# Post-attention LayerNorm tail: destination of the Sqrt warm-up activation on ScalarE, and the buffers live around it

A Trainium2 kernel in raw Bass for eight cores, reviewed for correctness before it was run.

## The reference

~~~python
import numpy as np
import jax
import jax.numpy as jnp
def _softmax(x, axis=-1):
    return jax.nn.softmax(x, axis=axis)
def _gelu(x):
    return jax.nn.gelu(x, approximate=True)
def _silu(x):
    return jax.nn.silu(x)
def _sigmoid(x):
    return jax.nn.sigmoid(x)
def _layernorm(x, axis=-1, eps=1e-5):
    m = jnp.mean(x, axis=axis, keepdims=True)
    v = jnp.var(x, axis=axis, keepdims=True)
    return (x - m) / jnp.sqrt(v + eps)
def _scatter_add(tgt, idx, src, axis=0):
    return tgt.at[idx].add(src)
def _segment_sum(src, seg, n):
    return jax.ops.segment_sum(src, seg, n)
kernel_name = 'mk_seq_postln_d1_jaxref_2048_3f3499'
def setup_inputs(seed: int = 0):
    np.random.seed(seed)
    _w = jnp.asarray
    def _L0_attn_setup():
        import jax, jax.numpy as jnp
        import numpy as np
        B, S, E, H, G = (2, 2048, 2048, 16, 4)
        D = E // H
        key = jax.random.key(seed)
        ks = jax.random.split(key, 7)
        scale = 1.0 / np.sqrt(E)
        x = jax.random.normal(ks[0], (B, S, E), dtype=jnp.float32)
        Wq = jax.random.normal(ks[1], (H, E, D), dtype=jnp.float32) * scale
        bq = jax.random.normal(ks[2], (H, D), dtype=jnp.float32) * 0.02
        Wk = jax.random.normal(ks[3], (G, E, D), dtype=jnp.float32) * scale
        bk = jax.random.normal(ks[4], (G, D), dtype=jnp.float32) * 0.02
        Wv = jax.random.normal(ks[5], (G, E, D), dtype=jnp.float32) * scale
        bv = jax.random.normal(ks[6], (G, D), dtype=jnp.float32) * 0.02
        return {'x': x, 'Wq': Wq, 'bq': bq, 'Wk': Wk, 'bk': bk, 'Wv': Wv, 'bv': bv}
    _L0_attn_in = _L0_attn_setup()
    def _L0_ffn_setup():
        import jax, jax.numpy as jnp
        import numpy as np
        D_MODEL = 2048
        HIDDEN = int(2 * D_MODEL * 4 / 3)
        def ternary_quant(w):
            s = jnp.mean(jnp.abs(w))
            q = jnp.clip(jnp.round(w / s), -1.0, 1.0) * s
            return w + jax.lax.stop_gradient(q - w)
        key = jax.random.key(seed)
        k0, k1, k2, k3 = jax.random.split(key, 4)
        x = jax.random.normal(k0, (4, 4096, D_MODEL), dtype=jnp.float32)
        std_in = 1.0 / np.sqrt(D_MODEL)
        std_h = 1.0 / np.sqrt(HIDDEN)
        w1 = jax.random.uniform(k1, (HIDDEN, D_MODEL), jnp.float32, -std_in, std_in)
        w3 = jax.random.uniform(k2, (HIDDEN, D_MODEL), jnp.float32, -std_in, std_in)
        w2 = jax.random.uniform(k3, (D_MODEL, HIDDEN), jnp.float32, -std_h, std_h)
        return {'x': x, 'w1': w1, 'w3': w3, 'w2': w2}
    _L0_ffn_in = _L0_ffn_setup()
    _d = {
        "L0_attn_x": _L0_attn_in["x"],
        "L0_attn_Wq": _L0_attn_in["Wq"],
        "L0_attn_bq": _L0_attn_in["bq"],
        "L0_attn_Wk": _L0_attn_in["Wk"],
        "L0_attn_bk": _L0_attn_in["bk"],
        "L0_attn_Wv": _L0_attn_in["Wv"],
        "L0_attn_bv": _L0_attn_in["bv"],
        "L0_ffn_w1": _L0_ffn_in["w1"],
        "L0_ffn_w3": _L0_ffn_in["w3"],
        "L0_ffn_w2": _L0_ffn_in["w2"],
    }
    _x0 = _d["L0_attn_x"]
    _d["L0_attn_x"] = jax.random.normal(jax.random.fold_in(jax.random.key(seed), 1), (4, 2048, 2048), dtype=_x0.dtype)
    del _x0
    return _d
def reference(L0_attn_x, L0_attn_Wq, L0_attn_bq, L0_attn_Wk, L0_attn_bk, L0_attn_Wv, L0_attn_bv, L0_ffn_w1, L0_ffn_w3, L0_ffn_w2):
    def _L0_attn_ref(x, Wq, bq, Wk, bk, Wv, bv):
        import jax, jax.numpy as jnp
        import numpy as np
        B, S, E, H, G = (2, 2048, 2048, 16, 4)
        D = E // H
        h, e, d = Wq.shape
        g = Wk.shape[0]
        per = h // g
        s = x.shape[1]
        q = jnp.einsum('bse,hed->bhsd', x, Wq) + bq[None, :, None, :]
        kg = jnp.einsum('bse,ged->bgsd', x, Wk) + bk[None, :, None, :]
        vg = jnp.einsum('bse,ged->bgsd', x, Wv) + bv[None, :, None, :]
        k = jnp.repeat(kg, per, axis=1)
        v = jnp.repeat(vg, per, axis=1)
        scores = jnp.einsum('bhqd,bhkd->bhqk', q, k) * (1.0 / np.sqrt(d))
        causal = jnp.triu(jnp.ones((s, s), dtype=bool), k=1)
        scores = jnp.where(causal[None, None, :, :], -jnp.inf, scores)
        attn = jax.nn.softmax(scores, axis=-1)
        out = jnp.einsum('bhqk,bhkd->bhqd', attn, v)
        return out.transpose(0, 2, 1, 3).reshape(x.shape[0], s, h * d)
    def _L0_ffn_ref(x, w1, w3, w2):
        import jax, jax.numpy as jnp
        import numpy as np
        D_MODEL = 2048
        HIDDEN = int(2 * D_MODEL * 4 / 3)
        def ternary_quant(w):
            s = jnp.mean(jnp.abs(w))
            q = jnp.clip(jnp.round(w / s), -1.0, 1.0) * s
            return w + jax.lax.stop_gradient(q - w)
        w1q = ternary_quant(w1)
        w3q = ternary_quant(w3)
        w2q = ternary_quant(w2)
        h1 = jnp.einsum('bsd,hd->bsh', x, w1q)
        h3 = jnp.einsum('bsd,hd->bsh', x, w3q)
        g = jax.nn.silu(h1) * h3
        return jnp.einsum('bsh,dh->bsd', g, w2q)
    x = L0_attn_x
    x = _layernorm(x + _L0_attn_ref(x, L0_attn_Wq, L0_attn_bq, L0_attn_Wk, L0_attn_bk, L0_attn_Wv, L0_attn_bv), axis=-1)
    x = _layernorm(x + _L0_ffn_ref(x, L0_ffn_w1, L0_ffn_w3, L0_ffn_w2), axis=-1)
    return x
~~~

## The kernel before

This version failed with a data race:

~~~text
RaceCondition: Single-core race (core 0)
WRITE(SM_174) without proper synchronization with prior op WRITE(SM_174) which is Activation instruction #235, but this WRITE is only synchronized with Activation instructions through #234.
Prior Instruction I-1436 : ACT Activation out=[dt.float32@SM_174_set+96:[[256, 128], [1, 1]]] in=[dt.float32@CFT_172_set+156:[[160, 128], [1, 1]], 0, 1, 0] func=ActivationFunctionType.Sqrt  update:S[s_act]++1
Current Instruction I-1441 : ACT Activation out=[dt.float32@SM_174_set+96:[[256, 128], [1, 4]]] in=[dt.float32@SM_174_set+25:[[256, 128], [2, 4]], dt.float32@CFT_172_set+156:[[160, 128], [1, 1]], 1, 0] func=ActivationFunctionType.Sqrt  update:S[s_act]++1
~~~

~~~python
import numpy as np
import ml_dtypes
import concourse.bass as bass
import concourse.mybir as mybir
from concourse.bass_utils import run_bass_kernel_spmd
F32 = mybir.dt.float32
BF16 = mybir.dt.bfloat16
AF = mybir.ActivationFunctionType
ALU = mybir.AluOpType
AX = mybir.AxisListType
BB, SS, EE, HH, GG, DD = 4, 2048, 2048, 16, 4, 128
HID, HIDP, NHC, NEC = 5461, 5504, 43, 16
NW2 = 44
CSM = float(np.float32(1.0 / np.sqrt(128.0)))
WCNT = float(np.float32(0.5 / (HID * EE)))
NF = 10
LAG = 2
C_ONE, C_BQ, C_BK, C_OTH, C_EPS = 0, 128, 144, 148, 156
CF = 160
R0, R1, R2, R3, RC = 0, 32768, 98304, 157952, 198912
UNITS = [[(b, 0)] for b in range(8)] + [[(8, 0), (9, 512)], [(10, 0), (11, 512)],
                                        [(12, 0), (13, 256), (14, 512), (15, 640)]]
NU = len(UNITS)
def _own(v, s):
    return 2 * s + (s & 1) if v == 0 else 2 * s + 1 - (s & 1)
class Prog:
    ENG = ("pe", "act", "dve", "pool", "sp")
    def __init__(self, nc):
        self.nc = nc
        self.sem = {}
        self.cnt = {}
        self.seen = {e: {} for e in self.ENG}
        self.todo = {e: [] for e in self.ENG}
        for e in ("pe", "act", "dve", "pool"):
            self.newsem(e)
    def newsem(self, name):
        self.sem[name] = self.nc.alloc_semaphore("s_" + name)
        self.cnt[name] = 0
    def wait(self, eng, after):
        for tok in after:
            if tok is None:
                continue
            name, val = tok
            if self.seen[eng].get(name, 0) < val:
                self.seen[eng][name] = val
                s = self.sem[name]
                self.todo[eng].append(lambda e, s=s, val=val: e.wait_ge(s, val))
    def put(self, eng, fn, after=(), sig=True):
        self.wait(eng, after)
        if not sig:
            self.todo[eng].append(fn)
            return None
        s = self.sem[eng]
        self.cnt[eng] += 1
        self.todo[eng].append(lambda e, fn=fn, s=s: fn(e).then_inc(s, 1))
        return (eng, self.cnt[eng])
    def dma(self, eng, out, in_, name, after=()):
        self.wait(eng, after)
        if name not in self.sem:
            self.newsem(name)
        s = self.sem[name]
        self.cnt[name] += 16
        self.todo[eng].append(lambda e, s=s: e.dma_start(out=out, in_=in_).then_inc(s, 16))
        return (name, self.cnt[name])
    def flush(self, blk):
        def run(eng):
            def body(e):
                for fn in self.todo[eng]:
                    fn(e)
            return body
        blk.sync(run("sp"))
        blk.gpsimd(run("pool"))
        blk.scalar(run("act"))
        blk.vector(run("dve"))
        blk.tensor(run("pe"))
def _build_nc():
    nc = bass.Bass("TRN2", target_bir_lowering=False)
    d_xT = nc.dram_tensor("xT", [4, 128, 8192], F32, kind="ExternalInput").ap()
    d_xq = nc.dram_tensor("xq", [8, 128, EE], F32, kind="ExternalInput").ap()
    d_wq = nc.dram_tensor("wq_sb", [HH, 128, 2048], F32, kind="ExternalInput").ap()
    d_wk = nc.dram_tensor("wk_sb", [GG, 128, 2048], F32, kind="ExternalInput").ap()
    d_wv = nc.dram_tensor("wv_sb", [128, 8192], F32, kind="ExternalInput").ap()
    d_w1 = nc.dram_tensor("w1_sb", [NHC, 128, 2048], F32, kind="ExternalInput").ap()
    d_w3 = nc.dram_tensor("w3_sb", [NHC, 128, 2048], F32, kind="ExternalInput").ap()
    d_w2 = nc.dram_tensor("w2_sb", [NW2, 128, 2048], F32, kind="ExternalInput").ap()
    d_cf = nc.dram_tensor("constf", [128, CF], F32, kind="ExternalInput").ap()
    d_bv = nc.dram_tensor("bvf", [128, 512], F32, kind="ExternalInput").ap()
    d_cb = nc.dram_tensor("constb", [128, 256], BF16, kind="ExternalInput").ap()
    d_out = nc.dram_tensor("out", [8, 128, EE], F32, kind="ExternalOutput").ap()
    d_sp = nc.dram_tensor("x1spill", [8, 128, EE], F32).ap()
    base = (nc.sbuf_base + 31) // 32 * 32
    def at(name, off, n, dt):
        return nc.alloc_sbuf_tensor_at(name, [128, n], dt, offset=base + off)
    X = [at("X%d" % c, (R0, R0 + 16384, R1, R1 + 16384)[c], 8192, BF16) for c in range(4)]
    WK = [at("WK%d" % g, R1 + 32768 + g * 4096, 2048, BF16) for g in range(GG)]
    WV = at("WV", R1 + 49152, 8192, BF16)
    XR = [at("XR%d" % s, R1 + s * 8192, 2048, F32) for s in range(8)]
    KT = [at("KT%d" % g, R2 + g * 4096, 2048, BF16) for g in range(GG)]
    VT = at("VT", R2 + 16384, 16 * 520, BF16)
    QT = [at("QT%d" % i, R2 + 33024 + i * 2048, 1024, BF16) for i in range(3)]
    WQ = [at("WQ%d" % i, R2 + 39168 + i * 4096, 2048, BF16) for i in range(3)]
    PT = [at("PT%d" % i, R2 + 51456 + i * 2048, 1024, BF16) for i in range(4)]
    BV = at("BV", R2 + 51456, 512, F32)
    ST = [at("ST%d" % i, R3 + i * 8192, 2048, F32) for i in range(5)]
    XB = [at("XB%d" % i, R2 + 35072 + i * 4096, 2048, BF16) for i in range(4)]
    XT = at("XT", R0, 16384, BF16)
    s_loc = list(range(8, 17)) + [26, 27, 28] + list(range(17, 25))
    g_loc = [25] + s_loc + list(range(8))
    SILF = [at("SILF%d" % i, R2 + s_loc[i] * 2048, 512, F32) for i in range(2 * NF)]
    G = [at("G%d" % i, R2 + g_loc[i] * 2048 if i < 29 else R1 + (i - 29) * 2048, 1024, BF16)
         for i in range(NHC)]
    QNE = [at("QNE%d" % i, R2 + i * 4096, 2048, BF16) for i in range(4)]
    QNL = [at("QNL%d" % i, R3 + 24576 + i * 4096, 2048, BF16) for i in range(4)]
    W2F = [at("W2F%d" % i, R1 + 28672 + i * 8192, 2048, F32) for i in range(3)]
    W2Q = [at("W2Q%d" % i, R1 + 28672 + 24576 + i * 4096, 2048, BF16) for i in range(3)]
    X2 = [at("X2_%d" % t, R0 + t * 8192 if t < 4 else R3 + (t - 4) * 8192, 2048, F32)
          for t in range(8)]
    CB = at("CB", RC, 256, BF16)
    CFT = at("CFT", RC + 1280, CF, F32)
    ACC = at("ACC", RC + 1920, 3 * 96, F32)
    SM = at("SM", RC + 3072, 256, F32)
    BNS = at("BNS", RC + 4096, 8 * 24, F32)
    RCA = at("RCA", RC + 4864, 128, F32)
    VO = at("VO", RC + 5376, 8 * 520, BF16)
    SIL = [at("SIL%d" % i, RC + 5376 + i * 2048, 512, F32) for i in range(2)]
    psum = nc.alloc_psum_tensor("ps", [128, 4096], F32)
    def bank(i, n=512, off=0):
        return psum[:, i * 512 + off:i * 512 + off + n]
    identb = CB[:, 0:128]
    tri = CB[:, 128:256]
    ones128 = CFT[:, C_ONE:C_ONE + 128]
    def col(t, i, n=1):
        return t[:, i:i + n]
    S_SUM, S_T, S_NT, S_NS = 0, 3, 6, 9
    S_MV, S_RSTD, S_NMR = 24, 48, 56
    S_MV2, S_RSTD2, S_NMR2, S_STD = 64, 80, 88, 96
    p = Prog(nc)
    put, dma = p.put, p.dma
    t_cf = dma("sp", CFT[:], d_cf, "cf")
    t_cb = dma("sp", CB[:], d_cb, "cb")
    t_bv = dma("sp", BV[:], d_bv, "bv")
    CHUNKS = (2, 3, 0, 1)
    t_wk, t_wv, t_x = [None] * GG, [None] * 2, [[None] * 4 for _ in range(4)]
    def load_x(c):
        for qu in range(4):
            t_x[c][qu] = dma("pool", X[c][:, qu * 2048:(qu + 1) * 2048],
                             d_xT[c][:, qu * 2048:(qu + 1) * 2048], "x%d%d" % (c, qu))
    t_wk[0] = dma("pool", WK[0][:], d_wk[0], "wk0")
    load_x(CHUNKS[0])
    for g in range(1, GG):
        t_wk[g] = dma("pool", WK[g][:], d_wk[g], "wk%d" % g)
    for hf in range(2):
        t_wv[hf] = dma("pool", WV[:, hf * 4096:(hf + 1) * 4096],
                       d_wv[:, hf * 4096:(hf + 1) * 4096], "wv%d" % hf)
    for c in CHUNKS[1:]:
        load_x(c)
    t_wq = [None] * HH
    q_done = [None] * HH
    def load_wq(h):
        t_wq[h] = dma("pool", WQ[h % 3][:], d_wq[h], "wq%d" % (h % 3),
                      [q_done[h - 3]] if h >= 3 else [])
    for h in range(3):
        load_wq(h)
    vt4 = VT[:].rearrange("p (k d) -> p k d", d=130)
    t_ones = put("dve", lambda e: e.memset(vt4[:, :, 128:129], 1.0))
    vo4 = VO[:].rearrange("p (k d) -> p k d", d=130)
    NAB = 2 * NHC
    KEEP = 5
    ab_tile = ([("w1", i) for i in range(NHC)] + [("w3", i) for i in range(KEEP, NHC)]
               + [("w3", i) for i in range(KEEP)])
    WT = ([("w1", i) for i in range(NF)] + [("w3", i) for i in range(NF)]
          + [(w, i) for i in range(NF, NHC) for w in ("w1", "w3")])
    NWT = len(WT)
    PRE = 8
    EARLY = [4, 3, 5]
    LATE = [4, 2, 2, 2, 2, 1, 5]
    spq = [("a", j) for j in range(PRE + 48)]
    ja = PRE + 48
    for k in range(NF):
        spq.append(("w", k))
        n = (EARLY + LATE)[k]
        spq += [("a", j) for j in range(ja, ja + n)]
        ja += n
    assert ja == NAB
    NE = len(spq)
    spq += [("w", k) for k in range(NF + KEEP, NWT)]
    sp_slot = [n % 5 if n < NE else (n - NE) % 3 for n in range(len(spq))]
    sp_at = [0]
    slot_free = [[] for _ in range(5)]
    t_ab, ab_slot = [None] * NAB, [None] * NAB
    t_wt, wt_slot = [None] * NWT, [None] * NWT
    def pump():
        while sp_at[0] < len(spq) and slot_free[sp_slot[sp_at[0]]] is not None:
            kind, i = spq[sp_at[0]]
            s = sp_slot[sp_at[0]]
            sp_at[0] += 1
            w, r = ab_tile[i] if kind == "a" else WT[i]
            t = dma("sp", ST[s][:], (d_w1 if w == "w1" else d_w3)[r], "st%d" % s,
                    slot_free[s] + (t_x[3] if kind == "a" and i == 0 else []))
            slot_free[s] = None
            if kind == "a":
                t_ab[i], ab_slot[i] = t, s
                if i >= NAB - KEEP:
                    k = NF + i - (NAB - KEEP)
                    t_wt[k], wt_slot[k] = t, s
            else:
                t_wt[i], wt_slot[i] = t, s
    ab_done = [[], [], []]
    ab_col = [0, 0, 0]
    def abs_tile(eng, j, parts):
        s = ab_slot[j]
        which = 0 if j < NHC else 1
        n = 2048 // parts
        toks = []
        for k in range(parts):
            a = col(ACC, which * 96 + ab_col[which])
            ab_col[which] += 1
            b = ST[s][:, k * n:(k + 1) * n]
            if eng == "act":
                toks.append(put("act", lambda e, a=a, b=b: e.activation(b, b, AF.Abs, accum_out=a),
                                [t_ab[j]]))
            else:
                toks.append(put("dve", lambda e, a=a, b=b: e.tensor_reduce(
                    a, b, AX.X, ALU.add, apply_absolute_value=True), [t_ab[j]]))
            if k == parts - 1:
                ab_done[which] = ab_done[which] + toks
                if j < NAB - KEEP:
                    slot_free[s] = toks
                    pump()
            yield
    pump()
    ab_next = [0]
    def abs_go(eng, parts):
        j = ab_next[0]
        ab_next[0] += 1
        for _ in abs_tile(eng, j, parts):
            yield
    def drain(gen):
        for _ in gen:
            pass
    bfree = [[] for _ in range(8)]
    u = 0
    kv_done = []
    t_kend, t_vend = [None] * 4, [None] * 4
    for c in CHUNKS:
        for g in range(GG):
            b = u % 8
            u += 1
            p.wait("pe", bfree[b] + [t_wk[g]])
            for ec in range(NEC):
                t = put("pe", lambda e, b=b, g=g, c=c, ec=ec: e.matmul(
                    bank(b), WK[g][:, ec * 128:(ec + 1) * 128], X[c][:, ec * 512:(ec + 1) * 512],
                    start=(ec == 0), stop=(ec == NEC - 1)),
                    [t_x[c][ec // 4]], sig=(ec == NEC - 1))
            t_kend[c] = t
            t = put("dve", lambda e, b=b, g=g, c=c: e.tensor_scalar(
                KT[g][:, c * 512:(c + 1) * 512], bank(b), CFT[:, C_BK + g:C_BK + g + 1], CSM,
                ALU.add, ALU.mult), [t, t_cf])
            bfree[b] = [t]
        bs = [(u + tt) % 8 for tt in range(4)]
        u += 4
        t_pv = [None] * 4
        def v_mm(tt, ecs):
            b = bs[tt]
            for ec in ecs:
                t_pv[tt] = put("pe", lambda e, b=b, c=c, tt=tt, ec=ec: e.matmul(
                    bank(b), X[c][:, ec * 512 + tt * 128:ec * 512 + (tt + 1) * 128],
                    WV[:, ec * 512:(ec + 1) * 512],
                    start=(ec == 0), stop=(ec == NEC - 1)),
                    (bfree[b] if ec == 0 else []) + [t_wv[ec // 8]], sig=(ec == NEC - 1))
        def v_out(tt):
            kb = c * 4 + tt
            t = put("dve", lambda e, b=bs[tt], kb=kb: e.tensor_tensor(
                vt4[:, kb * 4:kb * 4 + 4, 0:128],
                bank(b).rearrange("p (g d) -> p g d", g=4),
                BV[:].rearrange("p (g d) -> p g d", g=4), ALU.add), [t_pv[tt], t_bv])
            bfree[bs[tt]] = [t]
            if kb >= 8:
                t = put("dve", lambda e, kb=kb: e.tensor_scalar(
                    vo4[:, (kb - 8) * 4:(kb - 7) * 4, 0:129], vt4[:, kb * 4:kb * 4 + 4, 0:129],
                    CFT[:, C_OTH + kb - 8:C_OTH + kb - 7], None, ALU.mult), [t, t_ones])
            return t
        if c == CHUNKS[0]:
            for tt in range(4):
                v_mm(tt, range(8))
            for tt in range(4):
                v_mm(tt, range(8, NEC))
        else:
            for tt in range(4):
                v_mm(tt, range(NEC))
        for tt in range(4):
            kv_done = [v_out(tt)]
        t_vend[c] = t_pv[3]
    for _ in range(PRE):
        drain(abs_go("act", 1))
    t_xr = [dma("pool", XR[s][:], d_xq[s], "xr%d" % s,
                [t_vend[3] if s < 4 else t_kend[1] if s < 6 else t_vend[1]]) for s in range(8)]
    q_ready = [[None, None] for _ in range(HH)]
    def q_mm(h, hf, ec, b):
        if ec == 0:
            p.wait("pe", bfree[b] + [t_wq[h]] + (q_free[h] if hf == 0 else []))
        t = put("pe", lambda e: e.matmul(
            bank(b), WQ[h % 3][:, ec * 128:(ec + 1) * 128], X[hf][:, ec * 512:(ec + 1) * 512],
            start=(ec == 0), stop=(ec == NEC - 1)), sig=(ec == NEC - 1))
        if ec == NEC - 1:
            q_pe[(h, hf)] = (t, b)
            if hf == 1:
                q_done[h] = t
    def q_evac(h, hf):
        t, b = q_pe[(h, hf)]
        t = put("dve", lambda e: e.tensor_scalar(
            QT[h % 3][:, hf * 512:(hf + 1) * 512], bank(b), CFT[:, C_BQ + h:C_BQ + h + 1], None,
            ALU.add), [t] + (q_free[h] if hf == 0 else []))
        bfree[b] = [t]
        q_ready[h][hf] = t
    q_pe = {}
    q_free = {h: [] for h in range(HH)}
    for hf in range(2):
        for ec in range(NEC):
            q_mm(0, hf, ec, 7 if hf else 3)
        q_evac(0, hf)
    load_wq(3)
    def o_bank(h, s):
        if h == HH - 1:
            return (4, 4, 4, 7, 5, 5, 6, 6)[s]
        return (4, 4, 4, 5, 5, 5, 6, 6)[s]
    def o_off(h, s):
        return 132 * (s - min(r for r in range(8) if o_bank(h, r) == o_bank(h, s)))
    def oslot(h, s, n=129):
        return bank(o_bank(h, s), n, o_off(h, s))
    O_END = {4: 5, 5: 9, 6: 10, 7: 7}
    NST = HH * NU
    t_sc, t_ex, t_mk, t_av = [None] * NST, [None] * NST, [None] * NST, [None] * NST
    t_orel = {b: list(bfree[b]) for b in (4, 5, 6)}
    t_oall = {}
    def blk_of(b):
        i, typ = divmod(b, 2)
        return i, i + 8 * typ, 1024 - 128 * i
    def scores(gi):
        h, u = divmod(gi, NU)
        s0 = (gi % 2) * 1024
        p.wait("pe", [t_ex[gi - 2]] if gi >= 2 else bfree[0] + bfree[1] + bfree[2] + bfree[3])
        p.wait("pe", q_ready[h] + kv_done)
        for b, off in UNITS[u]:
            i, kb, n = blk_of(b)
            for o in range(0, n, 512):
                m = min(512, n - o)
                last = (b, off) == UNITS[u][-1] and o + 512 >= n
                t = put("pe", lambda e, kb=kb, i=i, o=o, m=m, off=off: e.matmul(
                    psum[:, s0 + off + o:s0 + off + o + m], KT[h // 4][:, kb * 128:(kb + 1) * 128],
                    QT[h % 3][:, i * 128 + o:i * 128 + o + m], start=True, stop=True), sig=last)
        t_sc[gi] = t
    def exps(gi):
        h, u = divmod(gi, NU)
        s0 = (gi % 2) * 1024
        n = {8: 1024, 9: 384, 10: 768}.get(u, 1024 - 128 * (u // 2))
        if u == 9:
            dst = PT[gi % 4][:].rearrange("p (k n) -> p k n", n=512)[:, :, 0:n]
            src = psum[:, s0:s0 + 1024].rearrange("p (k n) -> p k n", n=512)[:, :, 0:n]
        else:
            dst, src = PT[gi % 4][:, 0:n], psum[:, s0:s0 + n]
        t_ex[gi] = put("act", lambda e: e.activation(dst, src, AF.Exp),
                       [t_sc[gi], t_av[gi - 4] if gi >= 4 else None])
    def mask(gi):
        h, u = divmod(gi, NU)
        for b, off in UNITS[u]:
            if b % 2 == 0:
                pt = PT[gi % 4][:, off:off + 128]
                t_mk[gi] = put("dve", lambda e, pt=pt: e.tensor_tensor(pt, pt, tri, ALU.mult),
                               [t_ex[gi], t_cb])
    def av(gi):
        h, u = divmod(gi, NU)
        p.wait("pe", [t_ex[gi]])
        todo = [(b, off, s) for b, off in UNITS[u] for s in range(b // 2 + 1, 8)]
        diag = sorted([(b, off, b // 2) for b, off in UNITS[u]], key=lambda d: 1 - d[0] % 2)
        opened = set()
        for n, (b, off, s) in enumerate(todo + diag):
            i, kb, _ = blk_of(b)
            ob = o_bank(h, s)
            first = b == 0 and ob not in opened
            opened.add(ob)
            waits = [t_mk[gi]] if s == i and b % 2 == 0 else []
            v4, k0 = (vo4, i * 4) if s == i and b % 2 else (vt4, kb * 4)
            if first:
                waits = waits + (t_orel[ob] if ob != 7 else bfree[7])
            t = put("pe", lambda e, s=s, off=off, i=i, v4=v4, k0=k0, first=first, n=n: e.matmul(
                oslot(h, s), PT[gi % 4][:, off + (s - i) * 128:off + (s - i + 1) * 128],
                v4[:, k0 + h // 4, 0:129], start=first, stop=(n == len(todo) + len(diag) - 1),
                skip_group_check=True), waits, sig=(n == len(todo) + len(diag) - 1))
        t_av[gi] = t
        for ob, ue in O_END.items():
            if ue == u:
                t_oall[(h, ob)] = t
        if u == NU - 1 and h + 3 < HH:
            q_free[h + 3] = [t]
    t_res, t_spl = [None] * 8, [None] * 8
    t_bn = {}
    def o_evac(h, ob):
        ss = [s for s in range(8) if o_bank(h, s) == ob]
        n = len(ss)
        sums = psum[:, ob * 512 + 128:ob * 512 + 128 + 132 * (n - 1) + 1:132]
        rc = col(RCA, h * 8 + ss[0], n)
        t = put("dve", lambda e: e.reciprocal(rc, sums), [t_oall[(h, ob)]])
        for s in ss:
            xs = XR[s][:, h * 128:(h + 1) * 128]
            t = put("dve", lambda e, s=s, xs=xs: e.scalar_tensor_tensor(
                xs, oslot(h, s, 128), col(RCA, h * 8 + s), xs, ALU.mult, ALU.add),
                [t, t_xr[s]])
            t_res[s] = t
        t_orel[ob] = [t]
        bfree[ob] = [t]
        if h == HH - 1:
            for s in ss:
                t_spl[s] = dma("pool", d_sp[s], XR[s][:], "spl%d" % s, [t])
    def bnst(s, c):
        t_bn[(s, c)] = put("dve", lambda e: e.bn_stats(
            BNS[:, s * 24 + c * 6:s * 24 + c * 6 + 6], XR[s][:, c * 512:(c + 1) * 512]), [t_res[s]])
    QFILL = ({0: 3, 1: 4, 2: 3, 3: 3, 4: 3}, {6: 5, 7: 5, 8: 6})
    def scale_sum(which):
        a = ACC[:, which * 96:which * 96 + ab_col[which]]
        return put("dve", lambda e: e.reduce_sum(col(SM, S_SUM + which), a, AX.X), ab_done[which])
    def scale_mm(which, t, b):
        return put("pe", lambda e: e.matmul(bank(b, 1), ones128, col(SM, S_SUM + which),
                                            start=True, stop=True), bfree[b] + [t, t_cf])
    def scale_fin(which, t, b):
        put("dve", lambda e: e.tensor_scalar(col(SM, S_T + which), bank(b, 1), WCNT, None, ALU.mult),
            [t], sig=False)
        put("dve", lambda e: e.tensor_scalar(col(SM, S_NT + which), bank(b, 1), -WCNT, None,
                                             ALU.mult), sig=False)
        t = put("dve", lambda e: e.tensor_scalar(col(SM, S_NS + which), bank(b, 1), -2.0 * WCNT, None,
                                                 ALU.mult))
        bfree[b] = [t]
        t_scale[which] = t
    t_scale = [None] * 3
    qn_free = [[] for _ in range(8)]
    t_qn = [None] * NWT
    def qn_at(k):
        return k % 4 if k < NF + KEEP else 4 + (k - NF - KEEP) % 4
    def qn(k):
        return (QNE + QNL)[qn_at(k)]
    def ternary(dst, src, which, after):
        t = put("dve", lambda e: e.tensor_scalar(dst, src, col(SM, S_T + which), None, ALU.is_gt),
                after)
        return put("dve", lambda e: e.scalar_tensor_tensor(
            dst, src, col(SM, S_NT + which), dst, ALU.is_lt, ALU.subtract), [t])
    def quant(k):
        which = 0 if WT[k][0] == "w1" else 1
        s = wt_slot[k]
        if k < 4:
            qn_free[k] = [t_sc[NU * 4 * (k + 1) - 1]]
        if k == NF + KEEP:
            qn_free[4:8] = [slot_free[3], slot_free[3], slot_free[4], slot_free[4]]
        toks = []
        for hf in range(2):
            toks.append(ternary(qn(k)[:, hf * 1024:(hf + 1) * 1024],
                                ST[s][:, hf * 1024:(hf + 1) * 1024], which,
                                qn_free[qn_at(k)] + [t_wt[k], t_scale[which]]))
            if hf == 1:
                slot_free[s] = toks
                t_qn[k] = toks
                pump()
            yield
    def act_steps(h):
        return (1, 4, 6) if h < 12 else (1, 4, 6, 8) if h < 15 else (2, 4)
    def dve_steps(h):
        return (2, 3, 4, 6, 8) if h < 14 else (2, 3, 6, 8) if h < 15 else (4, 5)
    act_bg, dve_bg = [], []
    def step(lst, eng):
        while True:
            if not lst:
                lst.append(abs_go(eng, 2))
            try:
                next(lst[0])
                return
            except StopIteration:
                lst.pop(0)
    def ln_stats(ss):
        for s in ss:
            bnst(s, 3)
        for s in ss:
            t_var[s] = put("dve", lambda e, s=s: e.bn_aggr(
                col(SM, S_MV + 2 * s, 2),
                BNS[:, s * 24:(s + 1) * 24].rearrange("p (c k) -> p c k", k=6)), [t_bn[(s, 3)]])
    def ln_sqrt(mv0, s, n, after):
        mv = SM[:, mv0 + 2 * s:mv0 + 2 * (s + n)].rearrange("p (s k) -> p s k", k=2)
        sd = SM[:, S_STD + s:S_STD + s + n].rearrange("p (s k) -> p s k", k=1)
        return put("act", lambda e: e.activation(sd, mv[:, :, 1:2], AF.Sqrt, bias=col(CFT, C_EPS)),
                   after + [t_cf])
    def ln_rstd(mv0, rstd0, nmr0, s, n, t):
        mv = SM[:, mv0 + 2 * s:mv0 + 2 * (s + n)].rearrange("p (s k) -> p s k", k=2)
        sd, rs, nm = [SM[:, c0 + s:c0 + s + n].rearrange("p (s k) -> p s k", k=1)
                      for c0 in (S_STD, rstd0, nmr0)]
        t = put("dve", lambda e: e.reciprocal(rs, sd), [t])
        return put("dve", lambda e: e.scalar_tensor_tensor(
            nm, mv[:, :, 0:1], -1.0, rs, ALU.mult, ALU.mult), [t])
    def ln_scale(s):
        return ln_rstd(S_MV, S_RSTD, S_NMR, s, 4, ln_sqrt(S_MV, s, 4, t_var[s:s + 4]))
    t_var = [None] * 8
    t_nm = [None] * 8
    t_tr, t_xb = [[None, None] for _ in range(8)], [None] * 8
    t_xt = [[None, None] for _ in range(8)]
    def ln_bf(eng, s):
        after = [t_nm[s], t_av[NST - 1], t_tr[s - 4][1] if s >= 4 else None]
        if eng == "act":
            t_xb[s] = put("act", lambda e: e.activation(
                XB[s % 4][:], XR[s][:], AF.Identity, bias=col(SM, S_NMR + s),
                scale=col(SM, S_RSTD + s)), after)
        else:
            t_xb[s] = put("dve", lambda e: e.tensor_scalar(
                XB[s % 4][:], XR[s][:], col(SM, S_MV + 2 * s), col(SM, S_RSTD + s),
                ALU.subtract, ALU.mult), after)
    TRB = [(0, 1), (4, 7), (2, 3), (0, 1), (0, 1), (2, 3), (0, 1), (2, 3)]
    def ln_tr(s):
        for hf in range(2):
            b = TRB[s][hf]
            pb = bank(b).bitcast(BF16)
            p.wait("pe", bfree[b] + [t_xb[s], t_cb])
            for k_ in range(8):
                ec = hf * 8 + k_
                t = put("pe", lambda e, pb=pb, k_=k_, ec=ec: e.transpose(
                    pb[:, k_ * 128:(k_ + 1) * 128], XB[s % 4][:, ec * 128:(ec + 1) * 128], identb),
                    sig=(k_ == 7))
            t_tr[s][hf] = t
    xt3 = XT[:].rearrange("p (c t) -> p c t", t=1024)
    def ln_out(s):
        for hf in range(2):
            b = TRB[s][hf]
            pb = bank(b).bitcast(BF16).rearrange("p (c t) -> p c t", t=128)
            dst = xt3[:, hf * 8:hf * 8 + 8, s * 128:(s + 1) * 128]
            if hf == 0:
                t = put("dve", lambda e, pb=pb, dst=dst: e.tensor_copy(dst, pb), [t_tr[s][hf]])
            else:
                t = put("act", lambda e, pb=pb, dst=dst: e.activation(dst, pb, AF.Copy), [t_tr[s][hf]])
            bfree[b] = [t]
            t_xt[s][hf] = t
    for gi in range(NST + LAG):
        h, u = divmod(gi, NU)
        last = h == HH - 1
        if gi < NST:
            scores(gi)
        if gi >= LAG:
            av(gi - LAG)
        if gi < NST and not last:
            if h == 11 and u == 0:
                scale_fin(0, scale_mm(0, scale_sum(0), 7), 7)
            for hf in range(2):
                e0 = sum(v for k_, v in QFILL[hf].items() if k_ < u)
                for ec in range(e0, e0 + QFILL[hf].get(u, 0)):
                    q_mm(h + 1, hf, ec, 7)
        if gi < NST:
            exps(gi)
            if u in act_steps(h):
                step(act_bg, "act")
        if NU <= gi < NST and u < 2:
            o_evac(h - 1, 5 + u)
        if gi < NST:
            if not last and u == 5:
                q_evac(h + 1, 0)
            if not last and u == 9:
                q_evac(h + 1, 1)
                if h + 4 < HH:
                    load_wq(h + 4)
            mask(gi)
            if u == 7:
                o_evac(h, 4)
            if not last:
                if h >= 4 and u in (5, 10):
                    bnst((h % 4) * 2 + u // 10, h // 4 - 1)
                if u in dve_steps(h):
                    if h >= 12 and u == 2:
                        dve_bg.append(quant(h - 12))
                    step(dve_bg, "dve")
            elif u in (2, 3):
                bnst(4 + u, 2)
            elif u in dve_steps(h):
                step(dve_bg, "dve")
            elif u == 8:
                ln_stats((0, 1, 2))
            elif u == 9:
                o_evac(h, 7)
            elif u == 10:
                ln_stats((3,))
        if gi == NST - 1:
            while dve_bg:
                try:
                    next(dve_bg[0])
                except StopIteration:
                    dve_bg.pop(0)
            for b in range(4):
                bfree[b] = [t_ex[NST - 2 + b // 2]]
    put("act", lambda e: e.activation(col(SM, S_STD), col(CFT, C_EPS), AF.Sqrt), [t_cf])
    o_evac(HH - 1, 5)
    t = ln_scale(0)
    t_nm[0:4] = [t] * 4
    for s in range(2):
        ln_bf("dve", s)
        ln_bf("act", s + 2)
    o_evac(HH - 1, 6)
    for s in range(4):
        ln_tr(s)
        ln_out(s)
    for _ in range(2):
        drain(abs_go("act", 1))
    ln_stats((4, 5, 6, 7))
    t = ln_scale(4)
    t_nm[4:8] = [t] * 4
    un = [5]
    t_h1, t_h3, t_sil, t_g = {}, {}, {}, {}
    WK_OF = {WT[k]: k for k in range(NWT)}
    def unit(w, hc, hf):
        k = WK_OF[(w, hc)]
        b = un[0] % 8
        un[0] += 1
        p.wait("pe", bfree[b] + t_qn[k] + [x for s in range(4) for x in t_xt[hf * 4 + s]])
        for ec in range(NEC):
            t = put("pe", lambda e, ec=ec: e.matmul(
                bank(b), qn(k)[:, ec * 128:(ec + 1) * 128],
                XT[:, ec * 1024 + hf * 512:ec * 1024 + (hf + 1) * 512],
                start=(ec == 0), stop=(ec == NEC - 1)), sig=(ec == NEC - 1))
        if hf == 1:
            qn_free[qn_at(k)] = [t]
        (t_h1 if w == "w1" else t_h3)[(hc, hf)] = (t, b)
    def sil_of(hc, hf):
        return SILF[2 * hc + hf] if hc < NF else SIL[hf]
    def silu(hc, hf):
        t, b = t_h1[(hc, hf)]
        t = put("act", lambda e: e.activation(sil_of(hc, hf)[:], bank(b), AF.Silu,
                                              scale=col(SM, S_NS)),
                [t, t_scale[0], t_g[(hc - 1, hf)] if hc > NF else None])
        bfree[b] = [t]
        t_sil[(hc, hf)] = t
    def gate(hc, hf):
        t, b = t_h3[(hc, hf)]
        waits = [t, t_sil[(hc, hf)]] + (t_spl if hc == 29 else [])
        t = put("dve", lambda e: e.scalar_tensor_tensor(
            G[hc][:, hf * 512:(hf + 1) * 512], bank(b), col(SM, S_NS + 1), sil_of(hc, hf)[:],
            ALU.mult, ALU.mult), waits)
        bfree[b] = [t]
        t_g[(hc, hf)] = t
    unit("w1", 0, 0)
    unit("w1", 1, 0)
    ln_bf("act", 4)
    ln_bf("act", 5)
    ln_bf("dve", 6)
    ln_bf("dve", 7)
    ln_tr(4)
    ln_tr(5)
    ln_out(4)
    ln_out(5)
    unit("w1", 2, 0)
    ln_tr(6)
    ln_tr(7)
    ln_out(6)
    ln_out(7)
    for _ in range(LATE[0] - 2):
        drain(abs_go("act", 1))
    for k in range(3):
        silu(k, 0)
    for k in range(3):
        unit("w1", k, 1)
        silu(k, 1)
    for k in range(3, NF):
        drain(quant(k))
        if k > 3:
            for _ in range(LATE[k - 3]):
                drain(abs_go("act" if ab_next[0] < NAB - KEEP else "dve", 1))
        for hf in range(2):
            unit("w1", k, hf)
            silu(k, hf)
    assert ab_next[0] == NAB
    b = un[0] % 8
    un[0] += 1
    scale_fin(1, scale_mm(1, scale_sum(1), b), b)
    drain(quant(NF))
    drain(quant(NF + 1))
    t_w2a = [None] * NW2
    w2_free = [[t_spl[s] for s in range(3, 8)] for _ in range(3)]
    w2_n = [0]
    def w2_cols(j):
        return 2048 if j % 11 != 10 else 1536
    def load_w2a(j):
        s, n = w2_n[0] % 3, w2_cols(j)
        w2_n[0] += 1
        t_w2a[j] = (dma("pool", W2F[s][:, 0:n], d_w2[j][:, 0:n], "w2f%d" % s, w2_free[s]), s)
        w2_free[s] = None
    def abs_w2(j):
        (t, s), n = t_w2a[j], w2_cols(j)
        a, bb = ACC[:, 192 + j:193 + j], W2F[s][:, 0:n]
        t = put("act", lambda e: e.activation(bb, bb, AF.Abs, accum_out=a), [t])
        w2_free[s] = [t]
        ab_done[2] = [t]
        ab_col[2] += 1
    t_w2l = [None] * NW2
    def load_w2(j):
        s, n = w2_n[0] % 3, w2_cols(j)
        w2_n[0] += 1
        t_w2l[j] = (dma("pool", W2F[s][:, 0:n], d_w2[j][:, 0:n], "w2f%d" % s, w2_free[s]), s)
        w2_free[s] = None
    w2q_free = [[] for _ in range(3)]
    t_w2q = [None] * NW2
    def quant_w2(j):
        (t, s), n = t_w2l[j], w2_cols(j)
        q = j % 3
        toks = []
        for lo in range(0, n, 1024):
            hi = min(n, lo + 1024)
            toks.append(ternary(W2Q[q][:, lo:hi], W2F[s][:, lo:hi], 2,
                                w2q_free[q] + [t, t_scale[2]]))
        w2_free[s] = toks
        t_w2q[j] = toks
        if j + 3 < NW2:
            load_w2(j + 3)
    for j in range(3):
        load_w2a(j)
    w2a = [0]
    S2_HC = 37
    for hc in range(NHC):
        if hc >= 1:
            for hf in range(2):
                gate(hc - 1, hf)
        if hc >= NF:
            for hf in range(2):
                unit("w1", hc, hf)
                silu(hc, hf)
        for hf in range(2):
            unit("w3", hc, hf)
        if hc < NF:
            drain(quant(NF + hc + 2))
        elif hc + 1 < NHC:
            for w in ("w1", "w3"):
                drain(quant(WK_OF[(w, hc + 1)]))
        if hc >= 5:
            for _ in range(2 if hc % 2 else 1):
                if w2a[0] < NW2:
                    abs_w2(w2a[0])
                    if w2a[0] + 3 < NW2:
                        load_w2a(w2a[0] + 3)
                    w2a[0] += 1
        if hc == S2_HC:
            b = un[0] % 8
            un[0] += 1
            scale_fin(2, scale_mm(2, scale_sum(2), b), b)
            for j in range(3):
                load_w2(j)
        if hc in (S2_HC + 1, S2_HC + 2, S2_HC + 3):
            quant_w2(hc - S2_HC - 1)
    for hf in range(2):
        gate(NHC - 1, hf)
    t_fa = t_h3[(NHC - 1, 1)][0]
    t_gl = [t_g[(NHC - 1, 0)], t_g[(NHC - 1, 1)]]
    t_x1 = []
    for t in range(8):
        tok = dma("sp" if t % 2 else "pool", X2[t][:], d_sp[t], "x1r%d" % t, [t_fa] + t_gl + [t_spl[t]])
        t_x1.append(put("act", lambda e, t=t: e.activation(
            X2[t][:], X2[t][:], AF.Identity, bias=col(SM, S_NMR + t), scale=col(SM, S_RSTD + t)),
            [tok]))
    t_bank = [None] * 8
    def mm2(c, grp, hl, t):
        j = c * 11 + grp
        hc = grp * 4 + hl
        return put("pe", lambda e: e.matmul(
            bank(t), G[hc][:, t * 128:(t + 1) * 128], W2Q[j % 3][:, hl * 512:(hl + 1) * 512],
            start=(hc == 0), stop=(hc == NHC - 1)),
            (bfree[t] if hc == 0 else []) + t_w2q[j], sig=True)
    def x2_evac(c, t):
        xs = X2[t][:, c * 512:(c + 1) * 512]
        tok = put("dve", lambda e: e.scalar_tensor_tensor(
            xs, bank(t), col(SM, S_NS + 2), xs, ALU.mult, ALU.add), [t_bank[t], t_x1[t]])
        bfree[t] = [tok]
        return put("dve", lambda e: e.bn_stats(
            BNS[:, t * 24 + c * 6:t * 24 + c * 6 + 6], xs), [tok])
    def grp_hcs(grp):
        return 4 if grp < 10 else 3
    t_stats, t_std, out_t = [None] * 8, [None] * 8, []
    def ln2_stats(t):
        tok = put("dve", lambda e: e.bn_aggr(
            col(SM, S_MV2 + 2 * t, 2),
            BNS[:, t * 24:(t + 1) * 24].rearrange("p (c k) -> p c k", k=6)), [t_stats[t]])
        t_std[t] = ln_sqrt(S_MV2, t, 1, [tok])
    def ln2_out(t):
        tok = ln_rstd(S_MV2, S_RSTD2, S_NMR2, t, 1, t_std[t])
        for lo, hi in ((0, 2048),) if t < 7 else ((0, 1024), (1024, 2048)):
            xs = X2[t][:, lo:hi]
            if lo:
                to = put("dve", lambda e, xs=xs: e.tensor_scalar(
                    xs, xs, col(SM, S_MV2 + 2 * t), col(SM, S_RSTD2 + t), ALU.subtract, ALU.mult),
                    [tok])
            else:
                to = put("act", lambda e, xs=xs: e.activation(
                    xs, xs, AF.Identity, bias=col(SM, S_NMR2 + t), scale=col(SM, S_RSTD2 + t)), [tok])
            out_t.append(dma("sp", d_out[t][:, lo:hi], xs, "out", [to]))
    for c in range(4):
        tail = 8 if c == 3 else 9
        for grp in range(tail):
            for hl in range(4):
                for t in range(8):
                    tok = mm2(c, grp, hl, t)
            w2q_free[(c * 11 + grp) % 3] = [tok]
            if c * 11 + grp + 3 < NW2:
                quant_w2(c * 11 + grp + 3)
        for t in range(8):
            for grp in range(tail, 11):
                for hl in range(grp_hcs(grp)):
                    tok = mm2(c, grp, hl, t)
            t_bank[t] = tok
        for grp in range(tail, 11):
            w2q_free[(c * 11 + grp) % 3] = [tok]
        for t in range(8):
            t_stats[t] = x2_evac(c, t)
            if c == 3:
                ln2_stats(t)
                if t:
                    ln2_out(t - 1)
        if c == 3:
            ln2_out(7)
        for grp in range(tail, 11):
            if c * 11 + grp + 3 < NW2:
                quant_w2(c * 11 + grp + 3)
    p.wait("sp", [out_t[-1]])
    with nc.Block() as blk:
        p.flush(blk)
    return nc
def _host_shared(Wq, bq, Wk, bk, Wv, bv, w1, w3, w2):
    f32 = np.float32
    wq_sb = np.ascontiguousarray(
        Wq.reshape(HH, NEC, 128, DD).transpose(0, 2, 1, 3).reshape(HH, 128, 2048), dtype=f32)
    wk_sb = np.ascontiguousarray(
        Wk.reshape(GG, NEC, 128, DD).transpose(0, 2, 1, 3).reshape(GG, 128, 2048), dtype=f32)
    wv_cat = np.concatenate([Wv[g] for g in range(GG)], axis=1)
    wv_sb = np.ascontiguousarray(
        wv_cat.reshape(NEC, 128, 512).transpose(1, 0, 2).reshape(128, 8192), dtype=f32)
    def up(w):
        t = np.zeros((EE, HIDP), dtype=f32)
        t[:, :HID] = w.T
        return np.ascontiguousarray(
            t.reshape(NEC, 128, NHC, 128).transpose(2, 1, 0, 3).reshape(NHC, 128, 2048), dtype=f32)
    t = np.zeros((NW2 * 128, EE), dtype=f32)
    t[:HID, :] = w2.T
    w2_sb = np.ascontiguousarray(
        t.reshape(11, 4, 128, 4, 512).transpose(3, 0, 2, 1, 4).reshape(NW2, 128, 2048), dtype=f32)
    constf = np.zeros((128, CF), dtype=f32)
    constf[:, C_ONE:C_ONE + 128] = 1.0
    constf[:, C_BQ:C_BQ + HH] = bq.T
    constf[:, C_BK:C_BK + GG] = bk.T
    constf[:, C_EPS] = 1e-5
    bvf = np.ascontiguousarray(np.broadcast_to(
        np.concatenate([bv[g] for g in range(GG)]).reshape(1, 512), (128, 512)), dtype=f32)
    constb = np.zeros((128, 256), dtype=ml_dtypes.bfloat16)
    constb[:, 0:128] = np.eye(128, dtype=f32).astype(ml_dtypes.bfloat16)
    constb[:, 128:256] = np.triu(np.ones((128, 128), dtype=f32)).astype(ml_dtypes.bfloat16)
    return dict(wq_sb=wq_sb, wk_sb=wk_sb, wv_sb=wv_sb, w1_sb=up(w1), w3_sb=up(w3), w2_sb=w2_sb,
                constb=constb, bvf=bvf), constf
def kernel(L0_attn_x, L0_attn_Wq, L0_attn_bq, L0_attn_Wk, L0_attn_bk,
           L0_attn_Wv, L0_attn_bv, L0_ffn_w1, L0_ffn_w3, L0_ffn_w2):
    x = np.asarray(L0_attn_x, dtype=np.float32)
    shared, constf = _host_shared(
        np.asarray(L0_attn_Wq, dtype=np.float32),
        np.asarray(L0_attn_bq, dtype=np.float32),
        np.asarray(L0_attn_Wk, dtype=np.float32),
        np.asarray(L0_attn_bk, dtype=np.float32),
        np.asarray(L0_attn_Wv, dtype=np.float32),
        np.asarray(L0_attn_bv, dtype=np.float32),
        np.asarray(L0_ffn_w1, dtype=np.float32),
        np.asarray(L0_ffn_w3, dtype=np.float32),
        np.asarray(L0_ffn_w2, dtype=np.float32))
    in_maps = []
    rows_per_core = []
    for c in range(8):
        b, v = divmod(c, 2)
        own = np.concatenate([np.arange(_own(v, s) * 128, (_own(v, s) + 1) * 128) for s in range(8)])
        oth = np.concatenate([np.arange(_own(1 - v, s) * 128, (_own(1 - v, s) + 1) * 128)
                              for s in range(8)])
        rows_per_core.append((b, own))
        xb = x[b]
        m = dict(shared)
        xp = xb[np.concatenate([own, oth])]
        m["xT"] = np.ascontiguousarray(
            xp.reshape(4, 512, NEC, 128).transpose(0, 3, 2, 1).reshape(4, 128, 8192))
        m["xq"] = np.ascontiguousarray(xb[own].reshape(8, 128, EE))
        cf = constf.copy()
        for s in range(8):
            cf[:, C_OTH + s] = 1.0 if _own(1 - v, s) < _own(v, s) else 0.0
        m["constf"] = cf
        in_maps.append(m)
    nc = _build_nc()
    res = run_bass_kernel_spmd(nc, in_maps, core_ids=list(range(8)))
    y = np.empty((BB, SS, EE), dtype=np.float32)
    for c in range(8):
        b, rows = rows_per_core[c]
        y[b][rows] = res.results[c]["out"].reshape(1024, EE)
    return y
~~~

## The change

The kernel runs causal grouped-query attention, a residual LayerNorm, a ternary-weight SwiGLU block and a second LayerNorm on eight cores, in raw Bass with its own token-based semaphores. Right after the last Exp, a throwaway Sqrt on ScalarE brings the Sqrt table in early, so that the first LayerNorm does not wait for the switch. The change sends that throwaway result to SM column 120, which nothing else uses. The real standard-deviation columns starting at `S_STD` are then written only by `ln_sqrt`.

~~~diff
--- before.py
+++ after.py
@@ -587,9 +587,9 @@
                 except StopIteration:
                     dve_bg.pop(0)
             for b in range(4):
                 bfree[b] = [t_ex[NST - 2 + b // 2]]
-    put("act", lambda e: e.activation(col(SM, S_STD), col(CFT, C_EPS), AF.Sqrt), [t_cf])
+    put("act", lambda e: e.activation(col(SM, 120), col(CFT, C_EPS), AF.Sqrt), [t_cf])
     o_evac(HH - 1, 5)
     t = ln_scale(0)
     t_nm[0:4] = [t] * 4
     for s in range(2):
~~~

## The check

The check is the build for the chip, then a run in the instruction-level simulator with its race detector on. The run must end, and the outputs must be finite and agree with the reference within bounds. The ways it can end:

A. it passes
B. a data race: two accesses to the same memory (SBUF, PSUM or DRAM) that nothing orders, a PSUM bank conflict among them
C. a semaphore race: a wait that different increments can meet, or an increment or clear that is not ordered with a wait and can change what the wait sees
D. deadlock or hang: instructions wait on each other for ever, whether the build finds the cycle, the simulator stops, or the run times out
E. NaN or inf turns up in an output or on the way
F. wrong values: finite, but they differ from the reference by more than the check allows
G. a read of memory that was never written or still holds another tile's data, or an access out of bounds
H. the build refuses the kernel: no space, an operand or instruction that the hardware rules do not allow, or a check of the builder such as low-precision accumulation
I. the chip stops the program with an error

## The review, before the run

**The changed line.** The named SM columns end at `S_STD` + 7 = 103. SM has 256 columns, so column 120 is in bounds and has no other reader or writer. `ln_sqrt(S_MV, 0, 4)` is now the first writer of columns 96..99, so the reported write-after-write is gone. The later `ln_sqrt(S_MV2, t, 1)` writes 96+t again. It waits on a DVE `bn_aggr` token, and DVE had waited on the first Sqrt, so that pair is ordered.

The earlier run stopped at this Sqrt. Everything later in time has not been exercised by the detector.

**Checked and found safe**
- PSUM: `bfree[0..3]` hold the last two `t_ex` tokens. Banks 4 to 7 hold `o_evac` tokens, and `ln_tr` and `unit` wait on `bfree[b]`.
- XB over QT/WQ: `ln_bf` waits on `t_av[NST - 1]`, which follows every PE read there.
- XT over X0/X1: `ln_out` waits on a transpose token, later than all Q matmuls.
- QNL over ST3/ST4: `qn_free[4:8]` takes `slot_free[3]` and `slot_free[4]` at k = 15, after quants 10..14 have released them.
- KEEP tiles: their absolute sums run on DVE without overwriting the tile, so the signs survive.
- W2 sums: 50 chances for 44 tiles by hc = 37.
- X2 reload: it waits on `t_fa`, `t_gl` and `t_spl[t]`.
- Ternary signs: `ternary` yields -q, and `S_NS` = -s restores the sign.
- DMA semaphores: the `st`, `wq` and `w2f` slots have one transfer in flight each. `out` is waited on only at its full total.

**XR reused as W2F: the place that deserves the least trust.** XR[s] lies at R1 + 8192·s. `W2F[i]` starts at R1 + 28672 + 8192·i.
- W2F0 is R1+28672..36864: the second half of XR3 and the first half of XR4.
- W2F1 is R1+36864..45056: XR4 and XR5.
- W2F2 is R1+45056..53248: XR5 and XR6.

The first three loads wait only on `w2_free = [[t_spl[s] for s in range(3, 8)] for _ in range(3)]`. Those tokens say that the raw residual has been spilled to DRAM. They do not say that LayerNorm has finished reading XR.

Each spill is issued in `o_evac` after the residual add, before `ln_bf`. Later readers of the same bytes include:
- `ln_bf("act", 3)`, issued after the first `ln_sqrt`;
- `bnst(s, 3)` for s = 4..7 on DVE;
- `ln_bf("act", 4)` and `ln_bf("act", 5)`;
- `ln_bf("dve", 6)`.

None of these tokens reaches the Pool queue before `load_w2a(0)`. The last compute token Pool takes is the DVE end of `o_evac(HH - 1, 6)`. Through DVE that covers ACT only up to the first `ln_sqrt`.

The `load_w2a` calls appear late in the Python source, but Pool has its own instruction stream. After the last spill it has no other work, so it issues them as soon as the spills land. By rough timing, spills 6 and 7 (1 MiB each) finish around 7 µs after `o_evac(15, 6)`. Before `ln_bf` of slot 4, ACT still has its part of four `ln_out` calls, two full abs tiles of about 2 µs each and another Sqrt. The overlap is therefore realistic, and unordered whatever the timing. If the DMA lands first, LayerNorm reads w2 data.

G29 and above reuse XR0..XR3 safely: `gate` also waits on a PE token, and PE waited on `t_xb`. The W2F loads have no such path.

**Lesser doubt.** `gate(1, 0)` overwrites SILF[0], read by `gate(0, 0)` on the same DVE queue. It is a same-engine read followed by a write, and far later in time.

**Deadlock, space, numerics.** Pool and SP issue orders have no cycle. The layout is unchanged and built before. Nothing new can produce NaN.

Chances: A 0.12, B 0.79, C 0.01, D 0.01, E 0.01, F 0.04, G 0.01, H 0.01, I 0.00.

Forecast: B

## The result

The version failed with a data race.

~~~text
RaceCondition: Single-core race (core 0)
WRITE(W2F0_157) without proper synchronization with prior op READ(XR3_55) which is Activation instruction #238, but this WRITE is only synchronized with Activation instructions through #236. The current op is SDMA packets on SWDGE queue 0 (qPoolDynamic) engines 0,1,2,3,4,5,6,7,8,9,10,11,12,13,14,15 (#54 on engine 0).
Prior Instruction I-1445 : ACT Activation out=[dt.bfloat16@XB3_84_set:[[2048, 128], [1, 2048]]] in=[dt.float32@XR3_55_set:[[2048, 128], [1, 2048]], dt.float32@SM_174_set+59:[[256, 128], [1, 1]], dt.float32@SM_174_set+51:[[256, 128], [1, 1]], 0] func=ActivationFunctionType.Identity  update:S[s_act]++1
Current Instruction I-767 :  PL DMACopy out=[dt.float32@W2F0_157_set:[[2048, 128], [1, 2048]]] in=[dt.float32@w2_sb_set:[[2048, 128], [1, 2048]]] queue=qPoolDynamic mode=Copy oob_is_err=True cce_op=AluOpType.bypass single_packet=False ant_dge_precooked=False  update:S[s_w2f0]+=16
~~~

## The repair

A later version passed the same check. Against the failing version:

~~~diff
--- before.py
+++ after.py
@@ -674,7 +674,8 @@
     drain(quant(NF))
     drain(quant(NF + 1))
     t_w2a = [None] * NW2
-    w2_free = [[t_spl[s] for s in range(3, 8)] for _ in range(3)]
+    w2_free = [[x for s in range(3, 8) for x in (t_spl[s], t_xb[s])] + [t_ab[NAB - 1]]
+               for _ in range(3)]
     w2_n = [0]
     def w2_cols(j):
         return 2048 if j % 11 != 10 else 1536
~~~

## Why

**The fault.** The first W2 loads overwrite the residual tiles XR while LayerNorm may still be reading them. `XR[s]` starts at `R1 + s * 8192`, and `W2F[i]` starts at `R1 + 28672 + i * 8192`. Each is 8192 bytes per partition.

- XR3 is R1+24576 to R1+32768, and W2F0 is R1+28672 to R1+36864. They share the second half of XR3; W2F0 also takes the first half of XR4.
- W2F1 takes the rest of XR4 and the first half of XR5.
- W2F2 takes the rest of XR5 and the first half of XR6.

The loads wait only on this line:

`w2_free = [[t_spl[s] for s in range(3, 8)] for _ in range(3)]`

A `t_spl` token says that a spill DMA has finished reading XR. It says nothing of the `ln_bf` of tiles 3 to 6, which reads the same bytes on ScalarE and VectorE.

**The numbers in the message.** In the earlier message the warm-up Sqrt is Activation instruction #235, so the first `ln_sqrt` is #236. The loop `for s in range(2)` then issues `ln_bf("act", 2)` as #237 and `ln_bf("act", 3)` as #238. The last is the prior read of XR3.

Pool is known to be synchronized through #236 for this reason. The reciprocal in `ln_rstd` waits on #236, and `o_evac(HH - 1, 6)` comes later on the same VectorE queue. The last spills wait on a token of that `o_evac`. Nothing that Pool waits on is later than #236 on ScalarE, so I-767, the DMA into W2F0, is not ordered after #238.

In the Python source `load_w2a(0)` stands far below the `ln_bf` calls. That orders nothing, since Pool runs its own list and has no work between the last spill and this load.

The edit to SM column 120 did not create this race. The same lines stand in the version before, whose run stopped on the Sqrt pair. The edit removed that report and the run then got to the next one.

**The repair.** Adding `t_xb[s]` for s = 3 to 7 makes Pool wait for the `ln_bf` of each tile before it issues the loads.
- `t_xb[3]` is the reported read, and `t_xb[4]` and `t_xb[5]` are later on the same engine.
- `t_xb[6]` and `t_xb[7]` come from VectorE.
- The remaining `bn_stats` reads of XR4 and XR5 are covered too: those `ln_bf` calls wait on `t_nm`, which follows the aggregated statistics.

This is a true ordering and cures the race. W2F does not touch XR7, so the s = 7 tokens are more than this overlap needs.

`t_ab[NAB - 1]` is the completion of a weight load into an ST tile. The ST tiles lie at R3, outside W2F; beside the `t_xb` tokens this token is not needed to remove the reported overlap, and it holds the loads back further.

**Not settled.** The run stopped at the first pair, so it does not show whether the W2F1 and W2F2 pairs would also have been reported. Nor does it show whether any value was spoiled. The repair with `t_xb` alone is not run.

## On a chip

Yes, it could do harm: if the DMA lands before `ln_bf` or the remaining `bn_stats` has read its tile, LayerNorm reads W2 weights instead of the residual in the overwritten columns and the output is wrong; nothing in the kernel checks for it. This rests on the code's overlapping addresses and on the Trainium skill's "Trainium Architecture — The Big Picture", which says that engines run in parallel, synchronize only through semaphores, and that unsynchronized access to one memory is a real hazard. No run shown measures how the timing falls on a chip; the tool lists the read as the earlier operation.

## The review in hindsight

The review was right, and named the pair. Two steps decided it: laying W2F over XR by address, and asking what `t_spl` proves ("They do not say that LayerNorm has finished reading XR."). It then followed Pool's own queue and found that its knowledge of ScalarE ends at "the first `ln_sqrt`". That is the "through #236" of the message.

There is one real flaw. It lists `bnst(s, 3)` for s = 4 to 7 as readers of the same bytes. Column block 3 of XR6 starts at R1 + 49152 + 6144 = R1+55296, past the end of W2F2 at R1+53248, and XR7 lies wholly outside W2F. Only s = 4 and 5 count.

Its timing estimate pointed at slot 4 as the realistic overlap, while the tool reported slot 3. The estimate was not needed, as the review itself said: "unordered whatever the timing".

## What to carry to other kernels

When one buffer is laid over another, list every reader of the old bytes by address and check that the new writer's wait covers each of them. A token for a spill or copy covers that reader and whatever was ordered before it, not the other readers. A late place in the source gives no order to a DMA on a queue that is otherwise idle: work out the last instruction of each engine which that queue has waited for, directly or through another engine. After a race report is cleared, read on past the point where the earlier run stopped, because nothing later has been checked.
